# A change to a kernel

A Trainium2 kernel in raw Bass. Each change is traced through the code before it is run; then its result is given, and at the end why.

## The inputs

From the reference program:

~~~python
kernel_name = 'mk_macaron_d1_jaxref_r4_24a286'
~~~

The reference program's inputs, by name, type and shape:

~~~text
L0_attn_x: float32 [2, 2048, 256]
L0_attn_Wq: float32 [256, 256]
L0_attn_bq: float32 [256]
L0_attn_Wk: float32 [256, 256]
L0_attn_bk: float32 [256]
L0_attn_Wv: float32 [256, 256]
L0_attn_bv: float32 [256]
L0_attn_Wo: float32 [256, 256]
L0_attn_bo: float32 [256]
L0_ffn_gate_w: float32 [16, 256]
L0_ffn_Wg: float32 [16, 512, 256]
L0_ffn_Wu: float32 [16, 512, 256]
L0_ffn_Wd: float32 [16, 256, 512]
L0_ffn_Ws_g: float32 [512, 256]
L0_ffn_Ws_u: float32 [512, 256]
L0_ffn_Ws_d: float32 [256, 512]
~~~

## The kernel

This version passes the check below. Parts that the changes do not touch are left out, as marked.

~~~python
import itertools
from contextlib import ExitStack
import numpy as np
B, S, D = 2, 2048, 256
N = B * S
P = 128
NT = N // P
TPB = S // P
NQ = NT // 4
E, F = 16, 512
CAP = S * 2 // E
H, HD = 16, 16
VW = HD + 1
DC = D // P
FC = F // P
ROW = D + E
WQ = 16
EPS = 1e-5
# ... lines 19 to 25 stand in the diff
COLUMNS_AT = (32 * 1024, 64 * 1024)
TURNED_EARLY = 3
# ... lines 28 to 33 left out
ROWS_RING = 4
# ... lines 35 to 38 left out
class Signal:
    def __init__(self, sem, by):
        self.sem, self.by, self.base, self.total = sem, by, 0, 0
    def part(self, ins, amount):
        ins.then_inc(self.sem, amount)
# ... lines 44 to 52 stand in the diff
        if n > 0:
            eng.wait_ge(*self.at(n))
class Steps:
    def __init__(self, sem, names):
        self.sem, self.names, self.K = sem, names, len(names)
        self.at = {n: k for k, n in enumerate(names)}
# ... lines 59 to 63 left out
    def wait(self, eng, name, i, d=0):
        v = self.value(name, i, d)
        if isinstance(v, int) and v <= 0:
            return
        eng.wait_ge(self.sem, v)
    def done(self, ins, name):
        assert self.names[self.next] == name, (self.names[self.next], name)
        self.next = (self.next + 1) % self.K
        ins.then_inc(self.sem, 1)
    def skip(self, eng, i, names):
        first = self.at[names[0]]
        v = i * self.K + first
        if v > 0:
            eng.wait_ge(self.sem, v)
# ... lines 78 to 80 left out
        eng.sem_inc(self.sem, len(names))
def passes(eng, n, body, tail=1):
# ... lines 83 to 92 left out
        self.mode, self.S, self.V, self.P, self.free = None, 0, 0, 0, 0
        self.exps, self.scored, self.valued, self.masked = [], [], [], []
        self.ended, self.begin = {}, None
        self.before, self.step = None, None
# ... lines 97 to 101 left out
        o.mode, o.S, o.V, o.P, o.free = self.mode, self.S, self.V, self.P, self.free
        o.exps, o.scored, o.valued, o.masked = list(self.exps), list(self.scored), list(self.valued), list(self.masked)
        o.ended = dict(self.ended)
        o.before, o.step = self, step
# ... lines 106 to 114 left out
        self.NU, self.NI = len(frees), len(source)
# ... lines 116 to 129 left out
        u, at = o.S, o.pe
# ... lines 131 to 147 left out
        at = max(o.pe, o.exps[self.source[i]] + self.FREED)
# ... lines 149 to 175 left out
        n.pe, n.mode, n.P, n.free = max(o.pe + self.DRAIN, o.bank[j % 2]) + self.PIECE, "P", k + 1, w
# ... lines 177 to 182 left out
        for _ in range(self.ring):
# ... lines 184 to 228 left out
class Program:
# ... lines 230 to 242 left out
        self.shift = dram("shift", [B * H, 2, S])
    def counter(self, name, by=1):
        if name not in self.signals:
            self.signals[name] = Signal(self.own.sem(name), by)
        return self.signals[name]
    def region(self, st, name, size):
        at = self.nc.sbuf_base + -self.nc.sbuf_base % 32
# ... lines 250 to 255 left out
    def scope(self):
        st = ExitStack()
        nc = self.nc
        tag = f"{nc.next_id()}_"
        st.sb = lambda name, shape, dt=self.f32: st.enter_context(nc.sbuf_tensor(tag + name, shape, dt))
        st.ps = lambda name, shape, dt=self.f32: st.enter_context(nc.psum_tensor(tag + name, shape, dt))
        st.sem = lambda name: st.enter_context(nc.semaphore(tag + name))
        st.steps = lambda name, names: Steps(st.sem(name), names)
        return st
    def head_rows(self, a, b):
        return self.qk[a].rearrange("(b n h) s -> b n h s", b=B, h=H)[b]
    def load_stack(self, eng, dst, a, b, head, sem):
        tab, ds = self.head_rows(a, b), self.bass.ds
        for lo, n in ((0, 2 * HD), (2 * HD, HD)) if a == 0 else ((0, HD), (HD, 2 * HD)):
            eng.dma_start(dst[lo:lo + n, :].bitcast(self.f32), tab[0:n, ds(head - b * H, 1), :]).then_inc(sem, 16)
    def product3(self, pe, out, w_hi, w_lo, x_hi, x_lo, start, stop):
        pe.matmul(out, w_hi, x_hi, start=start, stop=False)
        pe.matmul(out, w_hi, x_lo, start=False, stop=False)
        return pe.matmul(out, w_lo, x_hi, start=False, stop=stop)
    def load_constants(self, st):
        nc, ALU, ACT = self.nc, self.ALU, self.ACT
        warm = st.sb("warm", [1, 1])
        self.ident = st.sb("ident", [P, P])
        self.tri = st.sb("tri", [P, P], self.bf16)
        self.ones = st.sb("ones", [P, P], self.bf16)
# ... lines 281 to 291 left out
        self.bits = st.sb("bits", [P, NBITS], self.i32)
        self.powers = st.sb("powers", [P, NBITS])
# ... lines 294 to 300 stand in the diff
        self.first_x = nc.alloc_sbuf_tensor_at("first_x", [P, EARLY, 4, D], self.f32, offset=self.stage_at + XQ_AT)
        self.columns = [nc.alloc_sbuf_tensor_at(f"columns_ahead{h}", [P, NQ, DC, 4 * P], self.f32r, offset=self.stage_at + COLUMNS_AT[h])
                        for h in range(2)]
        self.xn_ahead = nc.alloc_sbuf_tensor_at("xn_ahead", [P, AHEAD, 4, D], self.f32, offset=self.stage_at)
        self.lead_w = [nc.alloc_sbuf_tensor_at(f"lead_w{h}", [P, DC, 3 * D], self.f32r, offset=self.stage_at + LEAD_AT + h * DC * 3 * D * 4)
# ... lines 306 to 311 stand in the diff
        self.raw_masks = nc.alloc_sbuf_tensor_at("raw_masks", [P, 2 * P], self.f32, offset=self.stage_at + RAW_AT)
        self.raw_gate = nc.alloc_sbuf_tensor_at("raw_gate", [P, DC, E], self.f32, offset=self.stage_at + RAW_AT + 2 * P * 4)
        self.same_raw = same_expert
        self.s_ident, self.s_masks, self.s_gate = self.own.sem("ident_in"), self.own.sem("masks_in"), self.own.sem("gate_in")
        self.s_const = self.own.sem("constants")
        s_eps = self.own.sem("eps")
        with nc.Block() as blk:
            @blk.sync
            def _(sp):
# ... lines 321 to 323 left out
                sp.dma_start(self.ident[:, :], self.ins["c_ident"]).then_inc(self.s_ident, 16)
# ... lines 325 to 328 left out
            def _(a):
# ... lines 330 to 332 left out
            def _(dve):
                dve.memset(self.eps[:, :], EPS).then_inc(s_eps, 1)
# ... lines 335 to 340 left out
    def make_constants(self, g):
        ALU, at = self.ALU, 3 * 2 * E
# ... lines 343 to 345 left out
        g.tensor_tensor(self.gate[:, :, at + E:at + 2 * E], self.raw_gate[:, :, :], self.gate[:, :, at:at + E].bitcast(self.f32),
                        ALU.subtract).then_inc(self.s_const, 1)
# ... lines 348 to 356 left out
    def ffn(self, x, out, first=0, ready=0, lead=False):
        nc, ALU, ACT, AX, bass = self.nc, self.ALU, self.ACT, self.AX, self.bass
        f32, f32r, bf16 = self.f32, self.f32r, self.bf16
        J, NI, W = NQ, NQ + E, 4 * P
# ... lines 361 to 363 left out
        KN = 6
        with self.scope() as t:
# ... lines 366 to 393 left out
            rows = routing_at("rows", [P, 4, P], f32)
# ... lines 395 to 397 left out
            st6, mv = t.sb("st6", [P, 2, 4, 6]), t.sb("mv", [P, 2, 4, 2])
            std, rstd, shift = (t.sb(n_, [P, 2, 4]) for n_ in ("std", "rstd", "shift"))
            mx = t.sb("mx", [P, NT])
# ... lines 401 to 409 stand in the diff
                           for k, o in ((0, 0), (0, NT * E), (1, 0)))
            lgT = spare[:, 1, NT * E:NT * E + W]
            pL = lambda b: pD[:, b, :, :].rearrange("p r d -> p (r d)")
            by_tile = lambda b: (pX, pC)[b][:, :].rearrange("p (t h e) -> p t e h", h=2, e=E)
            pT = lambda q, c: pGU[:, 2 * ((q + 1 if ready else q) % 2) + c, :]
            pG, pU = (lambda b: pGU[:, b, :]), (lambda b: pGU[:, 2 + b, :])
# ... lines 416 to 418 left out
            kept = [sum(ring(q) == k for q in range(ready, J)) for k in range(KN)]
            def xq(q):
                return held(q) if ready else (self.first_x if q < first else xq_all)[:, q, :, :]
            def xn(q):
# ... lines 423 to 453 left out
            s_x = [sig(f"x{q}", 16) for q in range(J)]
# ... lines 455 to 462 left out
            s_LT, s_L, s_turned, s_T, s_G, s_U, s_D, s_tot, s_rpe = (sig("pe_" + n_) for n_ in
                ("LT", "L", "rows", "T", "G", "U", "D", "tot", "route"))
            s_std, s_xn, s_xh, s_ex, s_gelu, s_hh, s_wh = (sig("act_" + n_) for n_ in
                ("std", "xn", "xh", "ex", "gelu", "hh", "wh"))
            s_st6, s_mv, s_rstd, s_shift, s_xl, s_soft, s_rowed, s_mul, s_hl, s_ev, s_wl, s_wt, s_dif, s_cnt, s_v, s_go, s_hot, s_idx = (
# ... lines 468 to 698 left out
            def on_tensor(t_):
# ... lines 700 to 743 left out
                def gu(s, f, hook={}, h=None):
# ... lines 745 to 755 left out
                    for w, (ps, user, by) in enumerate(((pG, s_gelu, s_G), (pU, s_mul, s_U))):
                        user.wait(t_, n - 1)
                        for (k, cut), c in itertools.product(cuts, range(DC)):
                            cols = slice(f * P, (f + 1) * P)
# ... lines 760 to 770 left out
                def down(s, h, hook={}):
                    d = s - 2
                    if h == 0:
# ... lines 774 to 777 left out
                        else:
                            s_wl.wait(t_, 3 * newest(d) + 3)
# ... lines 780 to 782 left out
                    for q in (2 * h, 2 * h + 1):
                        for c in range(FC):
                            if lead and s == NI and q == 0:
                                t_.wait_ge(*s_hl.at(4 * d + c + 1))
                            m = rows_down(d, q, c, pD[:, q // 2, q % 2, :])
                            if (q, c) == (2 * h + 1, FC - 1):
# ... lines 789 to 806 stand in the diff
                    if c == FC - 1:
                        s_Dq.done(m)
                def last_item(s):
# ... lines 810 to 816 left out
                    t_.wait_ge(*s_hl.at(4 * d + FC))
                    s_wl.wait(t_, 3 * newest(d) + 3)
# ... lines 819 to 823 left out
                    t_.wait_ge(*s_hl.at(4 * d + 2 * FC - 1))
                    last_row(d, 2, range(FC - 1))
                    t_.wait_ge(*s_hl.at(4 * d + 2 * FC))
                    last_row(d, 2, range(FC - 1, FC))
                    last_row(d, 3, range(FC))
                def turn(item, c):
                    if c == 0:
                        s_rows[item % 2].wait(t_, (item - J) // 2 + 1)
                    if item > J:
                        s_xl.wait(t_, lowered(item - 1) + c + 1)
# ... lines 834 to 883 left out
                        gu(s, 2)
                        gu(s, 3)
# ... lines 886 to 894 stand in the diff
                    a.wait_ge(*s_mv.at(n + 1))
                    s_rstd.wait(a, n - 1)
                    s_std.done(a.activation(std[:, n % 2, :], mean[:, n % 2, :, 1], ACT.Sqrt, bias=self.eps[:, :]))
                def normalize(q):
                    n = q - ready
                    a.wait_ge(*s_shift.at(n + 1))
                    if ready:
                        s_LT.wait(a, ring(q) + 1 if ring(q) < AHEAD else 0)
                    elif q >= KN:
                        s_stored[q % KN].wait(a, 1)
                        s_LT.wait(a, q - KN + 1)
                    for j in range(4):
                        m = a.activation(xn(q)[:, j, :], xq(q)[:, j, :], ACT.Identity, bias=shift[:, n % 2, j:j + 1],
                                         scale=rstd[:, n % 2, j:j + 1])
                    s_xn.done(m)
                def columns(q):
                    a.wait_ge(*s_LT.at(q + 1))
                    for c in range(DC):
                        s_xh.done(a.activation(XT[0][:, q, c, :], pT(q, c), ACT.Copy))
# ... lines 914 to 936 left out
                def exps(b):
                    a.wait_ge(*s_dif.at(b + 1))
                    tiles = slice(b * TPB, (b + 1) * TPB)
                    s_ex.done(a.activation(ex[:, tiles, :], dif[:, tiles, :], ACT.Exp))
                def hidden(s, f, h=None):
                    gelu(s, f, h)
                    high(s, f, h)
                def gelu(s, f, h=None):
                    n, cut = number(s, f, h), piece_of(h)
                    a.wait_ge(*s_G.at(n + 1))
                    s_mul.wait(a, n - 1)
                    s_gelu.done(a.activation(gl[:, f % 2, cut], pG(f % 2)[:, cut], ACT.Gelu))
                def high(s, f, h=None):
                    i = s - 1
                    n, cut = number(s, f, h), piece_of(h)
                    a.wait_ge(*s_mul.at(n + 1))
                    if f == 0:
                        s_D.wait(a, 2 * (i - 1))
                    s_hh.done(a.activation(hT[0][:, i % 2, f, cut], hf[:, f % 2, cut], ACT.Copy))
# ... lines 956 to 997 left out
                for s in range(1, NI + 1):
# ... lines 999 to 1026 left out
                    if lead and s == NI:
                        s_D.wait(a, 2 * (NI - 1))
                        s_wl.wait(a, 3 * E)
                        self.counter("proj_w", 16).wait(a, 2)
                        s_wh.done(a.activation(self.lead_w[0][:, :, :], self.qkv_raw[:, :, :], ACT.Copy))
                    hidden(s, 1)
# ... lines 1033 to 1048 stand in the diff
                    if ready:
                        v.wait_ge(*self.added)
                    else:
                        v.wait_ge(*s_x[q].at(1))
                    s_mv.wait(v, n - 1)
                    for j in range(4):
                        m = v.bn_stats(st6[:, n % 2, j, :], xq(q)[:, j, :])
                    s_st6.done(m)
                    v.wait_ge(*s_st6.at(n + 1))
                    s_std.wait(v, n - 1)
                    s_shift.wait(v, n - 1)
                    self.settle(v)
                    for j in range(4):
                        m = v.bn_aggr(mean[:, n % 2, j, :], st6[:, n % 2, j, :])
                    s_mv.done(m)
                def scale(q):
                    n = q - ready
                    v.wait_ge(*s_std.at(n + 1))
                    s_xn.wait(v, n - 1)
                    s_rstd.done(v.reciprocal(rstd[:, n % 2, :], std[:, n % 2, :]))
                    v.wait_ge(*s_rstd.at(n + 1))
                    if lead:
                        s_shift.done(v.scalar_tensor_tensor(shift[:, n % 2, :], mean[:, n % 2, :, 0], -1.0, rstd[:, n % 2, :],
                                                            ALU.mult, ALU.mult))
                    else:
                        for j in range(4):
                            m = v.tensor_scalar(shift[:, n % 2, j:j + 1], mean[:, n % 2, j, 0:1], rstd[:, n % 2, j:j + 1], -1.0,
                                                ALU.mult, ALU.mult)
                        s_shift.done(m)
                def low_columns(q):
                    for c in range(DC):
                        v.wait_ge(*s_xh.at(2 * q + c + 1))
                        s_xl.done(v.tensor_tensor(XT[1][:, q, c, :], pT(q, c), XT[0][:, q, c, :].bitcast(f32), ALU.subtract))
# ... lines 1082 to 1088 left out
                def softmax_out(b):
# ... lines 1090 to 1094 left out
                    total = mx[:, ts].rearrange("p (t j) -> p j t", j=4).unsqueeze(3).to_broadcast([P, 4, 4, E])
# ... lines 1096 to 1159 left out
                def evacuate_last(d, rows=range(4)):
                    k = d % 2
                    s_sc[k].wait(v, (d - J) // 2)
                    s_wt.wait(v, d - J + 1)
                    for q in rows:
                        v.wait_ge(*s_Dq.at(q + 1))
                        s_evq.done(v.tensor_scalar(eo[:, k, q, :], own_bank(q), wt[:, k, q:q + 1], 0.5,
                                                   ALU.mult, ALU.mult))
# ... lines 1168 to 1191 left out
                def split(item, w):
                    s_wh.wait(v, 3 * (item - J) + w + 1)
                    split_lo(v, slot(item), w, s_wl)
# ... lines 1195 to 1225 stand in the diff
                    s_wl.done(v.tensor_tensor(self.lead_w[1][:, :, :], self.qkv_raw[:, :, :], self.lead_w[0][:, :, :].bitcast(f32),
# ... lines 1227 to 1232 stand in the diff
                    low_columns(TURNED_EARLY)
                    scale(J - 1)
# ... lines 1235 to 1255 left out
                for s in range(1, J + 1):
                    side(s, "b")
                    mul(s, 0)
                    if s == 1:
                        v.wait_ge(*s_turned.at(1))
                        s_rowed.done(v.tensor_copy(rows[:, :, :], pX[:, :].rearrange("p (j k) -> p j k", k=P)))
                        v.wait_ge(*s_rowed.at(1))
# ... lines 1263 to 1328 left out
            def on_gpsimd(g):
# ... lines 1330 to 1395 left out
                for d in range(J):
                    g.wait_ge(*s_ev.at(2 * (d + 1)))
                    s_so[d % 2].done(g.dma_start(ov[d], eo[:, d % 2, :, :]))
                    if d == J - 3:
                        g.wait_ge(*s_idx.at(1))
                        g.wait_ge(*s_scores.at(1))
                        for k in range(KN):
                            s_stored[k].wait(g, kept[k])
# ... lines 1404 to 1411 left out
    def projections(self, st, x):
        nc, ALU, ACT, bass, AX = self.nc, self.ALU, self.ACT, self.bass, self.AX
        f32, f32r, bf16, sig = self.f32, self.f32r, self.bf16, self.counter
        J, W, KS = NQ, 4 * P, ROWS_RING
        with self.scope() as t:
# ... lines 1417 to 1422 left out
            bias, minus_bias = t.sb("bias", [P, 4]), t.sb("minus_bias", [P, 4])
            head_of = t.sb("head_of", [P, 32], bf16)
            xq_ring = t.sb("xq", [P, 2, 4, D])
            xq = lambda q: xq_ring[:, q % 3 - 1, :, :] if q > 1 and q % 3 else self.lead_x[q % 3][:, :, :]
# ... lines 1427 to 1433 stand in the diff
            squares = t.sb("squares", [P, 6, W], bf16)
# ... lines 1435 to 1446 stand in the diff
            s_late = [sig(f"proj_scattered{e}", 32) for e in range(2)]
            def scattered(eng):
                for k in range(2):
                    eng.wait_ge(*s_sent[k].at(0))
                    eng.wait_ge(*s_late[k].at(1))
            s_T, s_Q, s_V, s_N, s_tt = (sig("proj_pe_" + n_) for n_ in ("T", "Q", "V", "N", "top"))
            s_std, s_xn, s_xh, s_sq, s_hi, s_ve = (sig("proj_act_" + n_) for n_ in ("std", "xn", "xh", "sq", "hi", "v"))
            s_set, s_st6, s_mv, s_rstd, s_shift, s_xl, s_turn, s_norm, s_top, s_flag = (
# ... lines 1455 to 1465 left out
            def on_sync(sp):
                def load(q):
                    if q == 3:
                        s_T.wait(sp, 2)
                    else:
                        s_xn.wait(sp, q - 2)
# ... lines 1472 to 1474 left out
                def store(n):
# ... lines 1476 to 1482 left out
                    from_ = both[:, n % KS, :, :, :].rearrange("p h u w -> p (h u) w").bitcast(f32)
# ... lines 1484 to 1487 left out
                for q in range(J):
# ... lines 1489 to 1494 left out
                    for half_ in range(2):
# ... lines 1496 to 1502 left out
                        for hh, at in enumerate(REST_AFTER):
                            if at == (q, half_):
                                self.load_head(sp, 0, hh, slice(S // 2, S), self.s_rest)
# ... lines 1506 to 1515 stand in the diff
                    t_.wait_ge(*s_xl.at(2 * (q + 1)))
                    s_sq.wait(t_, n - 2)
                    s_turn.wait(t_, n - 2)
                    for c in range(DC):
# ... lines 1520 to 1535 stand in the diff
                        s_ve.wait(t_, 2 * (q - 1) + r + 1)
                        for j in range(2):
# ... lines 1538 to 1542 left out
                def norms(q):
                    t_.wait_ge(*s_sq.at(4 * (q + 1)))
                    s_norm.wait(t_, q // 2)
                    for a_ in range(2):
                        at = 64 * a_ + 32 * (q % 2)
# ... lines 1548 to 1564 stand in the diff
                        rows(2)
                    if q + 1 < J:
# ... lines 1567 to 1576 left out
                s_tt.done(t_.transpose(pN[0:1, 0:P], top[:, :], self.ident[:, :]))
                for _ in range(FILL):
# ... lines 1579 to 1589 stand in the diff
                                         scale=rstd[:, q % 2, j:j + 1])
                    s_xn.done(m)
                def columns(q):
                    s_V.wait(a, 2 * (q - 1))
                    for c in range(DC):
                        a.wait_ge(*s_T.at(2 * q + c + 1))
                        s_xh.done(a.activation(xT[0][:, q % 2, c, :], pX[:, c, :], ACT.Copy))
                def square(n):
                    a.wait_ge(*(s_Q if n == 4 * J - 1 else s_turn).at(n + 1))
# ... lines 1599 to 1601 left out
                def high(n):
                    a.wait_ge(*(s_y.at(n + 1) if n < 2 * J - 1 else s_last_y.at(1)))
                    self.s_rows[n % KS].wait(a, n // KS)
                    s_hi.done(a.activation(half[0][:, n % KS, :, :], turns[n % 3][:, 0:2, :], ACT.Copy))
                def value(q, halves=range(2)):
                    for r in halves:
                        a.wait_ge(*s_V.at(2 * q + r + 1))
                        dst = self.vres[:, 4 * q + 2 * r:4 * q + 2 * r + 2, 0:H * VW].rearrange("p t (h w) -> p t h w", w=VW)
                        a.wait_ge(*s_clear.at(2))
# ... lines 1611 to 1620 stand in the diff
                    if q >= 1:
                        high(2 * q - 1)
# ... lines 1623 to 1637 left out
                a.activation(warm[:, :], self.eps[0:1, :], ACT.Exp)
                value(J - 1, (1,))
# ... lines 1640 to 1665 stand in the diff
                    s_shift.done(m)
                def low_columns(q):
                    for c in range(DC):
                        v.wait_ge(*s_xh.at(2 * q + c + 1))
                        s_xl.done(v.tensor_tensor(xT[1][:, q % 2, c, :], pX[:, c, :], xT[0][:, q % 2, c, :].bitcast(f32), ALU.subtract))
                def rotate(n):
                    q, u, k = n // 4, n % 2, n // 2 % 3
                    v.wait_ge(*(s_sq.at(n) if n == 4 * J - 1 else s_Q.at(n + 1)))
# ... lines 1674 to 1691 left out
                    s_norm.done(v.tensor_reduce(norm[:, q // 2:q // 2 + 1], pN[:, :], AX.X, ALU.max))
                s_set.done(v.memset(head_of[:, :], 0.0))
# ... lines 1694 to 1702 stand in the diff
                for q in range(J):
                    rotate(4 * q)
# ... lines 1705 to 1737 left out
            def on_gpsimd(g):
# ... lines 1739 to 1756 left out
                def low(n):
                    g.wait_ge(*s_hi.at(n + 1))
                    s_lo.done(g.tensor_tensor(half[1][:, n % KS, :, :], turns[n % 3][:, 0:2, :],
                                              half[0][:, n % KS, :, :].bitcast(f32), ALU.subtract))
# ... lines 1761 to 1767 stand in the diff
        return {"sync": on_sync, "tensor": on_tensor, "scalar": on_scalar, "vector": on_vector, "gpsimd": on_gpsimd}
    def load_projection_weights(self, sp):
# ... lines 1770 to 1772 left out
    def exact_shift(self):
        nc, ALU, ACT, bass, AX = self.nc, self.ALU, self.ACT, self.bass, self.AX
        KR, NEG = 3 * HD, -1e30
        OFF = S - P
        with self.scope() as t:
# ... lines 1778 to 1780 left out
            ident = t.sb("ident", [P, P], self.bf16)
# ... lines 1782 to 1789 left out
            s_ld, s_st, s_go = self.own.sem("load"), self.own.sem("store"), self.own.sem("go")
            s_mask, s_ident, s_again = self.own.sem("mask"), self.own.sem("ident"), self.own.sem("again")
            def guarded(eng, body):
                eng.wait_ge(*self.s_flag.at(3))
# ... lines 1794 to 1889 left out
        at = 64 * (hh % 2) + 3 * HD
# ... lines 1891 to 1893 left out
    def attention(self, x, out):
        nc, ALU, ACT, bass = self.nc, self.ALU, self.ACT, self.bass
        f32, f32r, sig = self.f32, self.f32r, self.counter
        NG, GH = B * H // 4, 4
        QB = S // 512
        KR = 3 * HD + 2
        GB = NG // B
        NR = 4
        RING = 3
        UNFED, BETWEEN = 3, 10
        with self.scope() as t:
# ... lines 1905 to 1912 left out
            st6, mv = t.sb("st6", [P, 4, 6]), t.sb("mv", [P, 4, 2])
# ... lines 1914 to 1916 left out
            bias, bias_v = t.sb("bias", [P, D]), t.sb("bias_v", [P, DC])
# ... lines 1918 to 2007 left out
            warm, minus = t.sb("warm", [1, 1]), t.sb("minus", [P, P], self.f32r)
# ... lines 2009 to 2227 left out
            def on_vector(v):
# ... lines 2229 to 2278 left out
                def statistics(m):
                    v.wait_ge(*s_free.at(place[m, 1, 1] + 1))
                    for j in range(4):
                        i = v.bn_stats(st6[:, j, :], mine_of(m)[:, j, :])
                    link(i)
                    self.settle(v)
                    for j in range(4):
                        i = v.bn_aggr(mv[:, j, :], st6[:, j, :])
                    link(i)
# ... lines 2288 to 2297 left out
                def normalize(m):
                    if m != APART:
                        s_out[m % 4].wait(v, m // 4 + 1)
                    for j in range(4):
                        i = v.tensor_scalar(rows_of(m, j), mine_of(m)[:, j, :], root[:, j:j + 1], shift[:, j:j + 1], ALU.mult, ALU.add)
                    self.s_norm.done(i)
# ... lines 2304 to 2338 left out
                def low_columns(q):
                    for c in range(DC):
                        v.wait_ge(*s_xh.at(2 * q + c + 1))
                        s_xl.done(v.tensor_tensor(self.columns[1][:, q, c, :], pT(q, c), self.columns[0][:, q, c, :].bitcast(f32), ALU.subtract))
# ... lines 2343 to 2345 left out
    def attn(self, x, out):
        sig = self.counter
        with self.scope() as st:
# ... lines 2349 to 2355 left out
            assert nc_at(self.nc) == self.stage_at + XQ_AT + 32 * 1024
            self.unsafe = st.sb("unsafe", [1, 1], self.i32)
# ... lines 2358 to 2364 stand in the diff
            @blk.sync
            def _(sp):
# ... lines 2367 to 2370 left out
            def _(t_):
# ... lines 2372 to 2375 left out
            def _(a):
# ... lines 2377 to 2380 left out
            def _(v):
# ... lines 2382 to 2385 left out
            def _(g):
# ... lines 2387 to 2389 left out
def build(nc, ins, out):
    prog = Program(nc, ins, out)
# ... lines 2392 to 2397 stand in the diff
        attention = prog.attn(prog.x1, prog.x2)
        prog.block(*attention, prog.ffn(prog.x2, out, ready=READY))
# ... lines 2400 to 2431 left out
def kernel(**inputs):
# ... lines 2433 to 2437 left out
    ins = {n: nc.dram_tensor(n, a.shape, mybir.dt.from_np(a.dtype), kind="ExternalInput").ap()
# ... lines 2439 to 2443 left out
~~~

## The check

Each version is built for the chip and then run in the instruction-level simulator with its race detector on. The run must end, and the outputs must be finite and agree with the reference within bounds. A version can fail by a data race, a semaphore race, a deadlock, NaN or inf, wrong values, a read of memory that it has not written, or a refusal by the build. The simulator fills memory that was never written with NaN and refuses most reads of bytes that still belong to an earlier tile. The race detector takes semaphore waits and drains, with what follows from them, as order. Queue order serves between TensorE's matmuls and transposes, except in the row-tile case below; on another engine it does not order a compute instruction's write after an earlier compute instruction's read, whatever the distance. It also counts as data races, when nothing orders them, two engines on one PSUM bank and 32-partition quadrant, reads included; two matmuls from different row tiles of one tiling mode into one bank and quadrant; and two Pool instructions in which different Q7 cores both read or both write the same 16 partitions, the cores being counted from each operand's start partition. A wait on an engine's compute instruction covers its earlier compute instructions. Most reads of SBUF or PSUM bytes last written under another tensor's name are refused, padding included.

## Change 1, to the kernel above

~~~diff
--- before.py
+++ after.py
@@ -19,7 +19,6 @@
 SAFE_NORMS = 14000.0
 XQ_AT = 100 * 1024
 EARLY = 2
-WARM = 40
 EO_AT, TRIG_AT = 164 * 1024, 132 * 1024 + 32
 LEAD_AT = 16 * 1024
 QKV_AT = 216 * 1024
@@ -44,9 +43,9 @@
         self.total += amount
     def done(self, ins):
         self.part(ins, self.by)
-    def bump(self, eng):
-        eng.sem_inc(self.sem, self.by)
-        self.total += self.by
+    def bump(self, eng, n=1):
+        eng.sem_inc(self.sem, n * self.by)
+        self.total += n * self.by
     def at(self, n):
         return self.sem, self.base + int(n * self.by)
     def wait(self, eng, n):
@@ -294,7 +293,6 @@
         self.gate = st.sb("gate", [P, DC, 7 * 2 * E], self.f32r)
         self.eps = st.sb("eps", [P, 1])
         self.token_of = st.sb("token_of", [P, TPB, E], self.f16)
-        self.lead = st.sb("lead", [P, 2, 4])
         self.last_rows = st.sb("last_rows", [P, 2, CAP // P], self.i32)
         self.settled = st.sem("settled")
         self.stage_at = nc.sbuf_base + -nc.sbuf_base % 32
@@ -306,6 +304,8 @@
                        for h in range(2)]
         self.lead_x = [nc.alloc_sbuf_tensor_at(f"lead_x{q}", [P, 4, D], self.f32, offset=self.stage_at + LEAD_AT + 2 * DC * 3 * D * 4 + q * 4 * D * 4)
                        for q in range(2)]
+        self.turned_x = [nc.alloc_sbuf_tensor_at(f"turned_x{h}", [P, 2, DC, 4 * P], self.f32r, offset=self.stage_at + (48 + 8 * h) * 1024)
+                         for h in range(2)]
         self.eo = nc.alloc_sbuf_tensor_at("eo", [P, 2, 4, D], self.f32, offset=self.stage_at + EO_AT)
         self.trig = nc.alloc_sbuf_tensor_at("trig", [P, 2, S], self.f32, offset=self.stage_at + TRIG_AT)
         self.qkv_raw = nc.alloc_sbuf_tensor_at("qkv_raw", [P, DC, 3 * D], self.f32, offset=QKV_AT)
@@ -401,9 +401,10 @@
             cand, either, drop = (t.sb(n_, [P, 1], self.i32) for n_ in ("cand", "either", "drop"))
             warm = t.sb("warm", [1, 1])
             ge, cnt = t.sb("ge", [P, 4 * P], bf16), t.sb("cnt", [P, 1], self.f16)
-            pGU = t.ps("pGU", [P, 4, W])
-            pD = t.ps("pD", [P, 2, 2, D])
-            pX, pC = t.ps("pX", [P, W]), t.ps("pC", [P, W])
+            banks = (self.banks if lead else t.ps("banks", [P, 8, W]))[:, :, :]
+            pGU = banks[:, 0:4, :]
+            pD = banks[:, 4:6, :].rearrange("p h (r d) -> p h r d", d=D)
+            pX, pC = banks[:, 6, :], banks[:, 7, :]
             spare = xr[:, :, :, :].rearrange("p k q w -> p k (q w)")
             mean = pC[:, 0:2 * 4 * 2].rearrange("p (k j w) -> p k j w", k=2, j=4) if lead else mv
             lg, dif, ex = (spare[:, k, o:o + NT * E].rearrange("p (t e) -> p t e", e=E)
@@ -789,18 +790,39 @@
                                 s_D.done(m)
                             if (q, c) in hook:
                                 side(s, hook[q, c])
+                def turn_lead():
+                    t_.wait_ge(*s_xn.at(J + 1))
+                    t_.wait_ge(*s_rowed.at(2))
+                    t_.wait_ge(*s_gelu.at(4 * NI))
+                    for c in range(DC):
+                        for j in range(4):
+                            m = t_.transpose(pGU[:, c, j * P:(j + 1) * P], self.lead_x[0][:, j, c * P:(c + 1) * P], self.ident[:, :])
+                        s_T.done(m)
+                def rows_lead():
+                    t_.wait_ge(*s_mul.at(4 * NI))
+                    s_wl.wait(t_, 3 * E + 1)
+                    t_.wait_ge(*s_xl.at(DC * (NI + 1)))
+                    for n in range(2):
+                        for c in range(DC):
+                            cols = slice(n * P, (n + 1) * P)
+                            m = self.product3(t_, pGU[:, 2 + n, :], self.lead_w[0][:, c, cols], self.lead_w[1][:, c, cols],
+                                              self.turned_x[0][:, 0, c, :], self.turned_x[1][:, 0, c, :], c == 0, c == DC - 1)
+                        s_turned.done(m)
+                    t_.wait_ge(*s_turned.at(3))
                 def last_down(d):
                     t_.wait_ge(*s_hl.at(4 * d + FC - 1))
                     s_wl.wait(t_, 3 * newest(d) + 3)
                     s_ev.wait(t_, 2 * d)
-                    for q in range(2):
+                    for q in range(3):
                         for c in range(FC - 1):
                             rows_down(d, q, c, own_bank(q))
                     t_.wait_ge(*s_hl.at(4 * (d + 1)))
                     for q in range(4):
-                        for c in range(FC - 1 if q < 2 else 0, FC):
+                        for c in range(FC - 1 if q < 3 else 0, FC):
                             m = rows_down(d, q, c, own_bank(q))
                         s_Dq.done(m)
+                        if q == 2:
+                            turn_lead()
                 def last_row(d, q, chunks):
                     for c in chunks:
                         m = rows_down(d, q, c, own_bank(q))
@@ -886,9 +908,7 @@
                 if not lead:
                     last_item(NI)
                 if lead:
-                    for _ in range(WARM):
-                        t_.matmul(pG(0)[:, 0:P], self.ones[:, :], self.ones[:, :],
-                                  start=True, stop=True)
+                    rows_lead()
             def on_scalar(a):
                 def deviation(q):
                     n = q - ready
@@ -1033,16 +1053,26 @@
                     if J - 3 <= s < J:
                         split(J, s - J + 3)
                     hidden(s, 2)
-                    hidden(s, 3)
+                    gelu(s, 3)
+                    if lead and s == NI:
+                        a.activation(warm[:, :], self.eps[0:1, :], ACT.Sqrt)
+                    high(s, 3)
+                def lead_rows(q, tiles):
+                    for j in tiles:
+                        m = a.activation(self.lead_x[q][:, j, :], self.lead_x[q][:, j, :], ACT.Identity, bias=shift[:, q, j:j + 1],
+                                         scale=rstd[:, q, j:j + 1])
+                    return m
                 if lead:
-                    s_mv.wait(a, J + 1)
-                    s_std.done(a.activation(std[:, J % 2, :], mv[:, J % 2, :, 1], ACT.Sqrt, bias=self.eps[:, :]))
-                    s_shift.wait(a, J + 1)
-                    for j in range(4):
-                        m = a.activation(self.lead_x[0][:, j, :], self.lead_x[0][:, j, :], ACT.Identity, bias=self.lead[:, 1, j:j + 1],
-                                         scale=self.lead[:, 0, j:j + 1])
-                    s_xn.done(m)
-                    s_xn.wait(a, J + 1)
+                    a.wait_ge(*s_mv.at(J + 2))
+                    s_std.done(a.activation(std[:, :, :], mv[:, :, :, 1], ACT.Sqrt, bias=self.eps[:, :]))
+                    a.wait_ge(*s_shift.at(J + 1))
+                    s_xn.done(lead_rows(0, (2, 3)))
+                    lead_rows(1, (0,))
+                    for c in range(DC):
+                        a.wait_ge(*s_T.at(2 * DC + c + 1))
+                        s_xh.done(a.activation(self.turned_x[0][:, 0, c, :], pGU[:, c, :], ACT.Copy))
+                    s_xn.done(lead_rows(1, (1, 2, 3)))
+                    a.wait_ge(*s_xn.at(J + 2))
             def on_vector(v):
                 def statistics(q):
                     n = q - ready
@@ -1195,31 +1225,43 @@
                 def split_at(s, at):
                     for item, w in splits(s, at):
                         split(item, w)
-                def lead_statistics():
-                    self.counter("proj_x_lead0", 16).wait(v, 1)
-                    s_mv.wait(v, J)
+                def lead_statistics(q):
+                    self.counter(f"proj_x_lead{q}", 16).wait(v, 1)
                     for j in range(4):
-                        m = v.bn_stats(st6[:, J % 2, j, :], self.lead_x[0][:, j, :])
+                        m = v.bn_stats(st6[:, q, j, :], self.lead_x[q][:, j, :])
                     s_st6.done(m)
-                    s_st6.wait(v, J + 1)
-                    s_std.wait(v, J)
+                    v.wait_ge(*s_st6.at(J + q + 1))
                     self.settle(v)
                     for j in range(4):
-                        m = v.bn_aggr(mv[:, J % 2, j, :], st6[:, J % 2, j, :])
+                        m = v.bn_aggr(mv[:, q, j, :], st6[:, q, j, :])
                     s_mv.done(m)
-                    s_std.wait(v, J + 1)
-                    s_rstd.done(v.reciprocal(self.lead[:, 0, :], std[:, J % 2, :]))
-                    s_rstd.wait(v, J + 1)
-                    s_shift.done(v.scalar_tensor_tensor(self.lead[:, 1, :], mv[:, J % 2, :, 0], -1.0, self.lead[:, 0, :],
-                                                        ALU.mult, ALU.mult))
+                def lead_scale():
+                    v.wait_ge(*s_mv.at(J + 2))
+                    v.wait_ge(*s_std.at(J + 1))
+                    s_rstd.done(v.reciprocal(rstd[:, :, :], std[:, :, :]))
+                    v.wait_ge(*s_rstd.at(J + 1))
+                    s_shift.done(v.scalar_tensor_tensor(shift[:, :, :], mv[:, :, :, 0], -1.0, rstd[:, :, :], ALU.mult, ALU.mult))
+                    v.wait_ge(*s_shift.at(J + 1))
+                    for j in range(2):
+                        m = v.tensor_scalar(self.lead_x[0][:, j, :], self.lead_x[0][:, j, :], rstd[:, 0, j:j + 1], shift[:, 0, j:j + 1],
+                                            ALU.mult, ALU.add)
+                    s_rowed.done(m)
+                def lead_low_columns():
+                    for c in range(DC):
+                        v.wait_ge(*s_xh.at(DC * NI + c + 1))
+                        s_xl.done(v.tensor_tensor(self.turned_x[1][:, 0, c, :], pGU[:, c, :], self.turned_x[0][:, 0, c, :].bitcast(f32),
+                                                    ALU.subtract))
                 def last_steps(s):
                     if s == NI + 1:
-                        lead_statistics()
-                        evacuate_last(NI - 1)
+                        lead_scale()
+                        evacuate_last(NI - 1, range(3))
+                        lead_low_columns()
+                        evacuate_last(NI - 1, (3,))
                         return
                     mul(s, 0)
                     low(s, 0)
                     evacuate(s, 0)
+                    lead_statistics(0)
                     evacuate(s, 1)
                     self.counter("proj_w", 16).wait(v, 2)
                     s_wh.wait(v, 3 * E + 1)
@@ -1227,6 +1269,8 @@
                                               ALU.subtract))
                     for f in range(1, FC):
                         mul(s, f)
+                        if f == 1:
+                            lead_statistics(1)
                         low(s, f)
                 if ready:
                     statistics(J - 1)
@@ -1427,7 +1471,7 @@
             xn = t.sb("xn", [P, 2, 4, D])
             st6, mv = t.sb("st6", [P, 2, 4, 6]), t.sb("mv", [P, 2, 4, 2])
             std, rstd, shift = (t.sb(n_, [P, 2, 4]) for n_ in ("std", "rstd", "shift"))
-            xT = [self.sk_at(f"xT{h}", [P, 2, DC, W], f32r, (16 + 8 * h) * 1024) for h in range(2)]
+            xT = [self.turned_x[h][:, :, :, :] for h in range(2)]
             turns = [turn_pair[:, 0, :, :], turn_pair[:, 1, :, :], turn_last[:, :, :]]
             both = self.rows_at("halves", [P, KS, 2, 2, W], f32r)
             half = [both[:, :, h, :, :] for h in range(2)]
@@ -1435,12 +1479,11 @@
             norm, top = t.sb("norm", [P, J // 2]), t.sb("top", [P, 1])
             best, prod = t.sb("best", [1, 2]), t.sb("prod", [1, 1])
             zero, warm = self.sq_at("zero", [B * H, 512], f32), t.sb("warm", [1, 1])
-            pX = t.ps("pX", [P, DC, W])
-            pQ = t.ps("pQ", [P, 3, W])
-            pV = t.ps("pV", [P, 2, 2, D])
-            pN = t.ps("pN", [P, W])
+            banks = self.banks[:, :, :]
+            pX, pQ = banks[:, 0:DC, :], banks[:, 2:5, :]
+            pV = banks[:, 5:7, :].rearrange("p r (j d) -> p r j d", d=D)
+            pN = banks[:, 7, :]
             s_x = [sig(f"x{k}", 16) for k in range(3)]
-            s_x1 = sig("proj_x_lead1", 16)
             s_c, s_zero = sig("proj_const", 16), sig("proj_zero", 16)
             s_trig_first, s_trig = sig("proj_trig_first", 16), sig("proj_trig", 16)
             s_sent = [sig(f"scattered{k}", 64) for k in range(2)]
@@ -1506,10 +1549,11 @@
             def on_tensor(t_):
                 def turn(q):
                     t_.wait_ge(*s_xn.at(q + 1))
+                    from_ = self.lead_x[1][:, :, :] if q == 1 else xn[:, q % 2, :, :]
                     for c in range(DC):
                         s_xl.wait(t_, 2 * (q - 1) + c + 1)
                         for j in range(4):
-                            m = t_.transpose(pX[:, c, j * P:(j + 1) * P], xn[:, q % 2, j, c * P:(c + 1) * P], self.ident[:, :])
+                            m = t_.transpose(pX[:, c, j * P:(j + 1) * P], from_[:, j, c * P:(c + 1) * P], self.ident[:, :])
                         s_T.done(m)
                 def rows(n):
                     q, k = n // 4, n % 4
@@ -1520,16 +1564,6 @@
                         cols = slice(k * P, (k + 1) * P)
                         m = self.product3(t_, pQ[:, n % 3, :], w[0][:, c, cols], w[1][:, c, cols],
                                           xT[0][:, q % 2, c, :], xT[1][:, q % 2, c, :], c == 0, c == DC - 1)
-                    s_Q.done(m)
-                def first_rows():
-                    cols = slice(0, P)
-                    for c in range(DC):
-                        t_.wait_ge(*s_xh.at(c + 1))
-                        for h in range(2):
-                            t_.matmul(pQ[:, 0, :], w[h][:, c, cols], xT[0][:, 0, c, :], start=(c, h) == (0, 0), stop=False)
-                    for c in range(DC):
-                        t_.wait_ge(*s_xl.at(c + 1))
-                        m = t_.matmul(pQ[:, 0, :], w[0][:, c, cols], xT[1][:, 0, c, :], start=False, stop=c == DC - 1)
                     s_Q.done(m)
                 def values(q, halves=range(2)):
                     for r in halves:
@@ -1548,17 +1582,13 @@
                         for u in range(2):
                             m = t_.matmul(pN[at:at + 32, :], head_of[:, :], squares[:, (4 * q + 2 * a_ + u) % 6, :], start=u == 0, stop=u == 1)
                     s_N.done(m)
-                for c in range(DC):
-                    for j in range(4):
-                        m = t_.transpose(pX[:, c, j * P:(j + 1) * P], self.lead_x[0][:, j, c * P:(c + 1) * P], self.ident[:, :])
-                    s_T.done(m)
+                s_T.bump(t_, DC)
+                s_Q.bump(t_, 2)
                 t_.wait_ge(*s_set.at(2))
                 for q in range(J):
-                    if q == 0:
-                        first_rows()
-                    else:
+                    if q >= 1:
                         rows(4 * q)
-                    rows(4 * q + 1)
+                        rows(4 * q + 1)
                     if q >= 1:
                         norms(q - 1)
                     else:
@@ -1579,11 +1609,11 @@
                     t_.matmul(pX[:, 0, 0:P], self.ones[:, :], self.ones[:, :], start=True, stop=True)
             def on_scalar(a):
                 def deviation(q):
-                    a.wait_ge(*s_mv.at(q))
-                    s_rstd.wait(a, q - 2)
+                    a.wait_ge(*s_mv.at(q - 1))
+                    s_rstd.wait(a, q - 3)
                     s_std.done(a.activation(std[:, q % 2, :], mv[:, q % 2, :, 1], ACT.Sqrt, bias=self.eps[:, :]))
                 def normalize(q):
-                    s_shift.wait(a, q)
+                    s_shift.wait(a, q - 1)
                     s_T.wait(a, 2 * (q - 1))
                     for j in range(4):
                         m = a.activation(xn[:, q % 2, j, :], xq(q)[:, j, :], ACT.Identity, bias=shift[:, q % 2, j:j + 1],
@@ -1611,10 +1641,8 @@
                         for j in range(2):
                             m = a.activation(dst[:, j, :, 0:HD], pV[:, r, j, :].rearrange("p (h w) -> p h w", w=HD), ACT.Copy)
                         s_ve.done(m)
-                s_xn.bump(a)
-                columns(0)
-                deviation(1)
-                normalize(1)
+                s_xn.bump(a, 2)
+                s_xh.bump(a, DC)
                 for q in range(J):
                     square(4 * q)
                     square(4 * q + 1)
@@ -1640,26 +1668,23 @@
                 high(2 * J - 1)
             def on_vector(v):
                 def statistics(q):
-                    if q == 1:
-                        v.wait_ge(*s_x1.at(0))
-                    else:
-                        s_x[q % 3].wait(v, q // 3 + (q % 3 == 2))
-                    s_mv.wait(v, q - 2)
+                    s_x[q % 3].wait(v, q // 3 + (q % 3 == 2))
+                    s_mv.wait(v, q - 3)
                     for j in range(4):
                         m = v.bn_stats(st6[:, q % 2, j, :], xq(q)[:, j, :])
                     s_st6.done(m)
-                    v.wait_ge(*s_st6.at(q))
-                    s_std.wait(v, q - 2)
-                    s_shift.wait(v, q - 2)
+                    v.wait_ge(*s_st6.at(q - 1))
+                    s_std.wait(v, q - 3)
+                    s_shift.wait(v, q - 3)
                     self.settle(v)
                     for j in range(4):
                         m = v.bn_aggr(mv[:, q % 2, j, :], st6[:, q % 2, j, :])
                     s_mv.done(m)
                 def scale(q):
-                    v.wait_ge(*s_std.at(q))
+                    v.wait_ge(*s_std.at(q - 1))
                     s_xn.wait(v, q - 1)
                     s_rstd.done(v.reciprocal(rstd[:, q % 2, :], std[:, q % 2, :]))
-                    v.wait_ge(*s_rstd.at(q))
+                    v.wait_ge(*s_rstd.at(q - 1))
                     for j in range(4):
                         m = v.tensor_scalar(shift[:, q % 2, j:j + 1], mv[:, q % 2, j, 0:1], rstd[:, q % 2, j:j + 1], -1.0,
                                             ALU.mult, ALU.mult)
@@ -1694,9 +1719,7 @@
                 v.wait_ge(*s_set.at(1))
                 with nc.allow_low_precision(reason="zeros and ones"):
                     s_set.done(v.tensor_reduce(head_of[:, 0:H], self.ident[:, :].rearrange("p (w h) -> p h w", h=H), AX.X, ALU.add))
-                statistics(1)
-                low_columns(0)
-                scale(1)
+                s_xl.bump(v, DC)
                 v.wait_ge(*s_c.at(1))
                 s_set.done(v.tensor_scalar(minus_bias[:, :], bias[:, :], -1.0, None, ALU.mult))
                 v.wait_ge(*s_set.at(3))
@@ -1761,7 +1784,7 @@
                 for n in range(2 * J - 1):
                     turned(n)
                     if n == 0:
-                        g.wait_ge(*s_xn.at(2))
+                        g.wait_ge(*s_T.at(2 * DC))
                         s_clear.done(g.memset(self.sk[:, 0, :, :].bitcast(f32), 1.0))
                     if 1 <= n <= POOL_LOW:
                         low(n - 1)
@@ -2358,7 +2381,9 @@
             self.s_rows = [sig(f"rows_stored{k}", 16) for k in range(ROWS_RING)]
             self.s_rest = sig("rest", 16 * 16)
             self.s_ld = [[sig(f"loaded{k}{pair}", 16 * 10) for pair in range(2)] for k in range(2)]
-            project, shift, attend = self.projections(st, x), self.exact_shift(), self.attention(x, out)
+            project = self.projections(st, x)
+            self.kept.close()
+            shift, attend = self.exact_shift(), self.attention(x, out)
             return [project, shift, attend]
     def block(self, *stages):
         with self.nc.Block() as blk:
@@ -2392,6 +2417,8 @@
     with prog.scope() as st:
         prog.own, prog.signals = st, {}
         prog.load_constants(st)
+        prog.kept = prog.scope()
+        prog.banks = prog.kept.ps("banks", [P, 8, 4 * P])
         prog.block(prog.ffn(ins["x"], prog.x1, first=EARLY, lead=True))
         for made in prog.signals.values():
             made.base = made.total
~~~

### Trace

1. The hunks in order.
 - `WARM` is deleted, and `bump` gains a count.
 - `self.lead` goes. `turned_x` (2 x 8 KiB at stage 48K and 56K) comes.
 - The FFN PSUM becomes slices of `banks`: pGU 0-3, pD 4-5, pX 6, pC 7.
 - Tensor tail: `turn_lead`, `rows_lead`, and `last_down` prefetching three rows. The WARM matmuls are gone.
 - Scalar tail: early Sqrt warm, `lead_rows`, two copies of columns.
 - Vector tail: `lead_statistics(0/1)`, `lead_scale`, `lead_low_columns`.
 - Projections: xT is `turned_x`. PSUM is sliced from `self.banks` (pX 0-1, pQ 2-4, pV 5-6, pN 7). Quarter 0's columns and first two row products and quarter 1's normalization are removed, replaced by bumps. The counts of st6, mv, std, rstd and shift move down by one. The Pool memset waits on `s_T`.
 - `kept` holds banks until after `projections`.

2. Removed names. `self.lead` is read only in removed lines, and `WARM` only in the removed loop. `s_x1` was waited only in `statistics(1)`, and the counter `proj_x_lead1` is now waited in `lead_statistics(1)`. Nothing dangles in the printed lines.

3. Space. PSUM `banks` is 8 x 512 x 4 = 16 KiB, the whole of PSUM, held by `kept` through the lead FFN. The lead FFN and projections take no other `ps` in print. `self.kept.close()` stands before `exact_shift` and `attention` allocate. The SBUF spans are lead_w 16-28K, lead_x 28-36K and turned_x 48-64K, which are disjoint. Whether another lead-FFN tensor sits at 48-64K is in left-out lines.

4. Banks handed across. `rows_lead` writes `pGU[:, 2 + n, :]`, banks 2 and 3. Projections read `pQ[:, n % 3, :]` for n = 0, 1, which is banks[2], banks[3], under the same tensor name. The bump of `s_Q` by 2 stands for them. These agree.

5. Statistics for the lead rows. Vector: `lead_statistics(0)` brings mv to J+1 = 9 and `lead_statistics(1)` brings it to 10. Scalar waits `s_mv.at(J + 2)` = 10, then does std to 9. `lead_scale` waits std 9, does the reciprocal (rstd 9), then shift 9. Scalar waits shift 9. Does the reciprocal into `rstd` race ACT's earlier normalize reads? The std wait of 9 covers ACT's earlier instructions. `s_mv.wait(v, J)` is gone, but `scale(J - 1)` made Vector wait on its own later `s_rstd`, so the st6 rewrite is ordered.

6. In-place rows. Vector rewrites lead_x[0] tiles 0, 1 (rowed 2, since one earlier `s_rowed.done` is printed). ACT rewrites tiles 2, 3 (xn J+1 = 9). `turn_lead` waits `s_xn.at(9)` and `s_rowed.at(2)`. Both halves are covered. It also waits gelu 96, so banks 0 and 1 have been read by the last G users.

7. Is there a circular wait? TensorE completes Dq 1, 2, 3 and then waits for xn and rowed. Those come from Vector's `lead_scale`, which precedes any evacuation. `evacuate_last(range(3))` needs Dq 3 only. Row 3 comes after `turn_lead`, and `lead_low_columns` needs only xh. No cycle shows.

8. The ACT copies of the columns: `a.wait_ge(*s_T.at(2 * DC + c + 1))`, then `a.activation(self.turned_x[0][:, 0, c, :], pGU[:, c, :], ACT.Copy)`. The threshold is 5 for c = 0 and 6 for c = 1. What has `s_T` reached before `turn_lead`? Quarters signal their transposes with `s_LT` (`columns(q)` waits `s_LT.at(q + 1)`), once each. The new `s_xh.at(DC * NI + c + 1)` says xh stands at 48 beforehand: 2 x 8 from quarters and 2 x 16 from experts. Each expert item's columns likely come from `turn(item, c)` on TensorE, one step for each c. Of the TensorE signals, LT serves quarters, L logits, rows (`s_turned`) the routing rows (1 done), G, U and D products, tot and route the routing. That leaves T for `turn(item, c)`, which gives E x DC = 32 increments. Its `done` line is left out, but the other counts leave no other place for it.

9. With 32 already there, `turn_lead` raises `s_T` to 33 and 34. The waits for 5 and 6 were met as early as the third expert item. Does anything else order ACT's copies after the transposes? ACT's program is `s_xn.done(lead_rows(0, (2, 3)))`, `lead_rows(1, (0,))`, then the copies. Only after that first xn may TensorE start `turn_lead`, so ACT has one [128, 256] activation of slack and no wait on TensorE. TensorE may also still be in rows 0-2 of `last_down`. So ACT reads bank 0 while or before TensorE writes it, all quadrants alike. The Trainium skill's PSUM page makes TensorE-write against ScalarE-read on one bank and quadrant a collision, whatever the columns.

10. Could a wait by TensorE order it the other way? `turn_lead` waits for xn J+1, issued before the copies. The next TensorE wait touching ACT's later work is `s_xl.at(50)`, in `rows_lead`, after the transposes. So the pair has no order in either direction. On the values side, stale gate products would be copied into turned_x[0] and spoil quarter 0. `lead_low_columns` waits `s_xh` 49 and 50, which stand for those early copies, so Vector's read of banks 0 and 1 is unordered against the transposes too.

11. The remaining places. In projections `statistics(2)` gives st6 1, mv 1. `deviation(2)` waits mv 1, `scale(2)` waits std 1, xn 1 (bumped to 2), and `normalize(2)` waits shift 1. For q = 7 the count is 6. These agree. `turn(1)` reads lead_x[1] and raises T from the bumped 2 to 4. Pool's `s_T.at(2 * DC)` = 4 is right there, because that signal is `proj_pe_T`, which starts at 0. `columns(1)` waits T 3, 4, and xh moves from the bumped 2 to 4. The load of quarter 3 into lead_x[0] waits T 2, met by the bump; the transposes ended before the previous block's end through xl 50 and turned 3.

12. Weighing. The one fault found is the ACT wait of 5 and 6 on an expert-transposes counter that already holds 32. It leaves ACT's copies of banks 0 and 1 unordered with `turn_lead`, on every schedule, and the detector would report it before the spoiled values are compared. The remaining uncertainty is the unseen `s_T.done` in the expert turn. The forecast is a data race on PSUM.

Verdict before the run: it fails with a data race (chance of passing: 14 in 100).

### Result

The version passed the check.

## Why change 1 passed

A near version read memory that it had not written, or went out of bounds:

~~~text
RuntimeError: Attempt to read data for psum tensor 6679_pQ (id: 6) accessed memory that's potentially conflicting with
  - 95_pGU (line 260, 
~~~

From that version to this one:

~~~diff
--- before.py
+++ after.py
@@ -402,7 +402,8 @@
             warm = t.sb("warm", [1, 1])
             ge, cnt = t.sb("ge", [P, 4 * P], bf16), t.sb("cnt", [P, 1], self.f16)
-            pGU = t.ps("pGU", [P, 4, W])
-            pD = t.ps("pD", [P, 2, 2, D])
-            pX, pC = t.ps("pX", [P, W]), t.ps("pC", [P, W])
+            banks = (self.banks if lead else t.ps("banks", [P, 8, W]))[:, :, :]
+            pGU = banks[:, 0:4, :]
+            pD = banks[:, 4:6, :].rearrange("p h (r d) -> p h r d", d=D)
+            pX, pC = banks[:, 6, :], banks[:, 7, :]
             spare = xr[:, :, :, :].rearrange("p k q w -> p k (q w)")
             mean = pC[:, 0:2 * 4 * 2].rearrange("p (k j w) -> p k j w", k=2, j=4) if lead else mv
@@ -1479,8 +1480,8 @@
             best, prod = t.sb("best", [1, 2]), t.sb("prod", [1, 1])
             zero, warm = self.sq_at("zero", [B * H, 512], f32), t.sb("warm", [1, 1])
-            pX = t.ps("pX", [P, DC, W])
-            pQ = t.ps("pQ", [P, 3, W])
-            pV = t.ps("pV", [P, 2, 2, D])
-            pN = t.ps("pN", [P, W])
+            banks = self.banks[:, :, :]
+            pX, pQ = banks[:, 0:DC, :], banks[:, 2:5, :]
+            pV = banks[:, 5:7, :].rearrange("p r (j d) -> p r j d", d=D)
+            pN = banks[:, 7, :]
             s_x = [sig(f"x{k}", 16) for k in range(3)]
             s_c, s_zero = sig("proj_const", 16), sig("proj_zero", 16)
@@ -1784,5 +1785,5 @@
                     turned(n)
                     if n == 0:
-                        g.wait_ge(*s_xn.at(2))
+                        g.wait_ge(*s_T.at(2 * DC))
                         s_clear.done(g.memset(self.sk[:, 0, :, :].bitcast(f32), 1.0))
                     if 1 <= n <= POOL_LOW:
@@ -2381,5 +2382,7 @@
             self.s_rest = sig("rest", 16 * 16)
             self.s_ld = [[sig(f"loaded{k}{pair}", 16 * 10) for pair in range(2)] for k in range(2)]
-            project, shift, attend = self.projections(st, x), self.exact_shift(), self.attention(x, out)
+            project = self.projections(st, x)
+            self.kept.close()
+            shift, attend = self.exact_shift(), self.attention(x, out)
             return [project, shift, attend]
     def block(self, *stages):
@@ -2415,4 +2418,6 @@
         prog.own, prog.signals = st, {}
         prog.load_constants(st)
+        prog.kept = prog.scope()
+        prog.banks = prog.kept.ps("banks", [P, 8, 4 * P])
         prog.block(prog.ffn(ins["x"], prog.x1, first=EARLY, lead=True))
         for made in prog.signals.values():
~~~

The easiest place to break was the hand-over of PSUM between two blocks. `rows_lead` now forms quarter 0's first two row products in the lead FFN, at `pGU[:, 2 + n, :]`, and projections only count them with `s_Q.bump(t_, 2)` before reading them through `pQ`.

The check refuses most reads of bytes last written under another tensor's name. The near version had separate `pGU` and `pQ` tensors, and its message names that pair: a read of `6679_pQ` conflicting with `95_pGU`.

Here `prog.banks` is allocated once and both sides slice it. `pGU = banks[:, 0:4, :]` puts the products in banks 2 and 3, and `pX, pQ = banks[:, 0:DC, :], banks[:, 2:5, :]` reads banks 2 and 3 for n = 0 and 1. The owner stays open until `self.kept.close()`, after `self.projections(st, x)`, so later stages can allocate PSUM.

The rule comes from the check and the message. The diff also moves the wait before Pool's memset to `s_T.at(2 * DC)`; the message does not concern that line. The near version's `pX` and `pQ`, allocated in that order, likely fell on the same physical banks; whether a chip would have read the right values is not run.

The trace in hindsight. The forecast was wrong. Step 8 went wrong: it gave `s_T` 32 increments before `turn_lead` because "the other counts leave no other place for it", while noting that no `done` line was printed. That elimination was an assumption, and steps 9, 10 and 12 rest on it.

The printed waits pointed elsewhere. ACT waits `s_T.at(2 * DC + c + 1)`, 5 and 6, while beside it Vector waits `s_xh.at(DC * NI + c + 1)`, 49 and 50. Two different bases in one change suggest that the counters differ, with `s_T` likely at 4 before `turn_lead`. Then 5 and 6 are exactly the two new `s_T.done(m)`, and ACT's copies follow the transposes. The clean run of the race detector fits this. The race that step 12 gives "on every schedule" does not exist in the passing version.

Step 4 did reach the deciding place: the same banks under the same tensor name. Its bank numbers recount correctly.

To carry over. When a change leaves PSUM results for a later block to read, check that writer and reader use one tensor name and the same banks. Do not build a certain race on a counter value whose increments were only inferred, least of all against a new threshold that suggests another value.
